# A change to a kernel

A Trainium2 kernel in raw Bass. Each change is traced through the code before it is run; then its result is given, and at the end why.

## The inputs

The reference program's inputs, by name, type and shape:

~~~text
L0_attn_in_features: float32 [2, 2048, 256]
L0_attn_q_proj_weight: float32 [256, 256]
L0_attn_k_proj_weight: float32 [256, 256]
L0_attn_v_proj_weight: float32 [256, 256]
L0_attn_o_proj_weight: float32 [256, 256]
L0_ffn_router_DE: float32 [256, 8]
L0_ffn_w_in_shared_FD: float32 [512, 256]
L0_ffn_w_out_shared_DF: float32 [256, 512]
L0_ffn_w_swiglu_FD: float32 [512, 256]
L0_ffn_w_in_eDF: float32 [8, 256, 512]
L0_ffn_w_swiglu_eDF: float32 [8, 256, 512]
L0_ffn_w_out_eFD: float32 [8, 512, 256]
L1_attn_W: float32 [512, 256]
L1_ffn_W1: float32 [1024, 256]
L1_ffn_b1: float32 [1024]
L1_ffn_W2: float32 [256, 1024]
L1_ffn_b2: float32 [256]
~~~

## The kernel

This version passes the check below. Parts that the changes do not touch are left out, as marked.

~~~python
from contextlib import ExitStack, contextmanager
import concourse.bass as bass
from concourse import mybir
F32 = mybir.dt.float32
F32R = mybir.dt.float32r
BF16 = mybir.dt.bfloat16
I32 = mybir.dt.int32
ALU = mybir.AluOpType
ACT = mybir.ActivationFunctionType
AX = mybir.AxisListType
P = 128
BATCH, SEQ, D = 2, 2048, 256
TOK = BATCH * SEQ
DC = D // P
TILES = TOK // P
TB = 4
BT = TB * P
BLOCKS = TOK // BT
HEADS, DH = 16, D // 16
HG = 4
GROUPS = HEADS // HG
# ... lines 22 to 27 left out
EXPERTS, TOP_K, FF = 8, 2, 512
FC = FF // P
D_FF = 4 * D
# ... lines 31 to 37 stand in the diff
    return handle
def sems(k, stem, names):
    return [sem(k, f"{stem}_{n}") for n in names.split()]
# ... lines 41 to 47 left out
            def _(pool):
                for handle in k["used"]:
                    pool.sem_clear(handle)
def wait_past(eng, sem, value):
    if not isinstance(value, int) or value > 0:
        eng.wait_ge(sem, value)
def hold(eng, k, sem, value):
    eng.wait_ge(sem, value)
    eng.sem_inc(k["passed"], 1)
def is_first(i):
    return isinstance(i, int) and i == 0
def is_last(i, count):
    return isinstance(i, int) and i == count - 1
def at_least(value):
    return max(value, 0) if isinstance(value, int) else value
def over_blocks(eng, count, body):
    for j in range(2):
        body(j, j, 0)
    if count > 4:
        with eng.Fori(1, count // 2 - 1) as n:
            for j in range(2):
                body(2 * n + j, j, n)
    for j in range(2):
        body(count - 2 + j, j, count // 2 - 1)
# ... lines 72 to 97 left out
def phase_constants(k):
    nc = k["nc"]
    made, picked = sems(k, "constants", "made picked")
    with nc.Block() as block:
        @block.gpsimd
        def _(pool):
# ... lines 104 to 109 left out
            pool.affine_select(out=k["causal"][:, :], in_=k["causal"][:, :], compare_op=ALU.is_ge, fill=-3.0e38,
                               base=0, pattern=[[-1, P]], channel_multiplier=1).then_inc(picked, 1)
            pool.affine_select(out=k["ident"][:, :], in_=k["ident"][:, :], compare_op=ALU.not_equal, fill=1.0,
                               base=0, pattern=[[-1, P]], channel_multiplier=1).then_inc(picked, 1)
            pool.affine_select(out=k["head_sel"][:, :], in_=k["head_sel"][:, :], compare_op=ALU.is_ge, fill=0.0,
                               base=0, pattern=[[-DH, P // DH]], channel_multiplier=1).then_inc(picked, 1)
            pool.wait_ge(picked, 3)
            pool.affine_select(out=k["head_sel"][:, :], in_=k["head_sel"][:, :], compare_op=ALU.is_ge, fill=0.0,
                               base=DH - 1, pattern=[[DH, P // DH]], channel_multiplier=-1).then_inc(picked, 1)
# ... lines 119 to 140 left out
        last = dve.tensor_scalar(out(t), w["X"][:, bass.ds(first + TB * b + t, 1), :], w["moments"][:, j, t, 0:1],
                                 w["rstd"][:, j, t:t + 1], ALU.subtract, ALU.mult)
    last.then_inc(w["xn_ok"], 1)
def phase_qkv(k):
    nc, io = k["nc"], k["io"]
    with ExitStack() as mem:
        def sb(name, shape, dt):
            return mem.enter_context(nc.sbuf_tensor(name, shape, dt))
        def ps(name, shape, dt=F32):
            return mem.enter_context(nc.psum_tensor(name, shape, dt))
# ... lines 151 to 153 left out
        xn = sb("xn1", [P, 2, TB, D], F32)
# ... lines 155 to 164 left out
        over = sb("over", [1, 2, 8], F32)
        zeros = sb("shift_zeros", [P, HEADS * TOK * 3 // P], BF16)
# ... lines 167 to 208 left out
            def _(pool):
                pool.memset(zeros[:, :].bitcast(I32), 0).then_inc(zero_ok, 1)
                pool.wait_ge(zero_ok, 1)
                pool.memset(k["first_stacks"][1][SHIFT_ROWS:P], 1.0).then_inc(zero_ok, 1)
                pool.wait_ge(zero_ok, 2)
                def body(i, j, n):
                    pool.wait_ge(part2_ok, i + 1)
                    wait_past(pool, parts_out[j], 48 * n)
                    pool.tensor_tensor(part3[:, j], rest[:, j], part2[:, j], ALU.subtract).then_inc(part3_ok, 1)
                over_blocks(pool, BLOCKS, body)
# ... lines 219 to 352 left out
    for slots, dst, m in ((Q_SLOTS, Q, 0), (K_SLOTS, K, 1)):
# ... lines 354 to 356 left out
def phase_shift(k):
    nc, io = k["nc"], k["io"]
    QT = SEQ // P
    with ExitStack() as mem:
        def sb(name, shape, dt):
            return mem.enter_context(nc.sbuf_tensor(name, shape, dt))
# ... lines 363 to 378 left out
            def _(sp):
                with where_unsafe(sp):
                    load_stacks(sp, io, 0, 0, Q[:, :, :], K[:, :, :], loaded)
                    with sp.Fori(0, GROUPS - 1) as g:
                        for b in range(BATCH):
                            hold(sp, k, scores_ok, EACH * (BATCH * g + b + 1))
                            load_stacks(sp, io, g + b, 1 - b, Q[:, :, :], K[:, :, :], loaded)
                    sp.wait_ge(scores_ok, EACH * (UNITS - 1))
                    load_stacks(sp, io, GROUPS - 1, 1, Q[:, :, :], K[:, :, :], loaded)
                    sp.wait_ge(loaded, 16 * 12 * UNITS)
# ... lines 389 to 449 left out
def phase_attention(k):
    nc, io = k["nc"], k["io"]
# ... lines 452 to 459 left out
    with ExitStack() as mem:
        def sb(name, shape, dt):
            return mem.enter_context(nc.sbuf_tensor(name, shape, dt))
# ... lines 463 to 472 left out
        ones_ok, zero_ok, v_ok, scores_ok, exp_ok, mask_ok, pv_ok, sums_ok, turned_ok, inv_ok, result_ok = sems(
            k, "attention", "ones_ok zero_ok v_ok scores_ok exp_ok mask_ok pv_ok sums_ok turned_ok inv_ok result_ok")
# ... lines 475 to 478 left out
            def load(eng, u, g, j):
                load_stacks(eng, io, g, j, Q[j], K[j], loaded[j])
                load_shifts(eng, u, j)
# ... lines 482 to 485 left out
                def store(u, j, n):
                    for q in range(SLICES):
                        hold(sp, k, result_ok, SLICES * u + q + 1 + 2)
                        to = io["attended"].rearrange("g b (s t p) c -> (g b) s p t c", p=P, t=TB)
                        sp.dma_start(to[bass.ds(u, 1), q].rearrange("o p t c -> p (o t) c"),
                                     result[:, q % 2].rearrange("p t h d -> p t (h d)")).then_inc(stored[q % 2], 16)
# ... lines 492 to 502 left out
            def _(pool):
                pool.memset(K[1][SHIFT_ROWS:P], 1.0).then_inc(ones_ok, 1)
                pool.wait_ge(ones_ok, 1)
                with pool.Fori(0, UNITS // 2) as n:
                    for j in range(2):
                        u = 2 * n + j
                        for g in DIAG:
                            off = TILE_LIST[g][2]
                            block_of = probs[:, g % PROB_BUFS, :, off:off + P]
                            hold(pool, k, exp_ok, 2 * NT * u + 2 * g + 2 + 2)
                            pool.affine_select(out=block_of, in_=block_of, compare_op=ALU.is_ge, fill=0.0, base=0,
                                               pattern=[[0, HG], [1, P]], channel_multiplier=-1).then_inc(mask_ok, 1)
            @block.scalar
            def _(act):
                act.sem_inc(exp_ok, 2)
                with act.Fori(0, UNITS // 2) as n:
                    for j in range(2):
                        u = 2 * n + j
                        for g, (q, t, off) in enumerate(TILE_LIST):
                            for p in range(2):
                                s = 2 * g + p
                                if p == 0:
                                    act.wait_ge(pv_ok, NT * u + g + 1)
                                act.wait_ge(scores_ok, 2 * NT * u + s + 1)
                                act.activation(probs[:, g % PROB_BUFS, 2 * p:2 * p + 2, off:BT],
                                               ps_s[:, s % SCORE_BUFS, :, off:BT], ACT.Exp).then_inc(exp_ok, 1)
# ... lines 529 to 620 left out
def phase_tokens(k):
    nc, io = k["nc"], k["io"]
    FULL = [P, TB, EXPERTS, EXPERTS]
    RANKS, PLACES, CHOSEN = 12, 6, 7
    with ExitStack() as mem:
        def sb(name, shape, dt):
            return mem.enter_context(nc.sbuf_tensor(name, shape, dt))
        def ps(name, shape, dt=F32):
            return mem.enter_context(nc.psum_tensor(name, shape, dt))
# ... lines 630 to 633 left out
        rows = sb("attended_rows", [P, 2, TB, GROUPS, HG * DH], F32)
        aT_hi, aT_lo = sb("aT_hi", [P, DC, BT], F32R), sb("aT_lo", [P, DC, BT], F32R)
        xn = sb("xn2", [P, 2, TB, D], F32)
# ... lines 637 to 645 left out
        before = sb("before", [P, P], BF16)
        ones = sb("ones_square", [P, P], BF16)
        region_int = sb("region_int", [P, EXPERTS], I32)
        region = sb("region", [P, EXPERTS], F32)
        base = sb("next_row", [P, EXPERTS], F32)
        place = sb("place", [P, TB, EXPERTS], F32)
        picked = sb("picked", [P, TOP_K, TB, EXPERTS], F32)
# ... lines 653 to 665 stand in the diff
        tile_row = sb("tile_row_f", [1, SLOT_TILES], F32)
        end_row = sb("end_row", [1, EXPERTS], I32)
        wi_hi, wi_lo = sb("w_in_hi", [P, DC, FF], F32R), sb("w_in_lo", [P, DC, FF], F32R)
        wg_hi, wg_lo = sb("w_swiglu_hi", [P, DC, FF], F32R), sb("w_swiglu_lo", [P, DC, FF], F32R)
        wo_hi, wo_lo = sb("w_out_hi", [P, FC, D], F32R), sb("w_out_lo", [P, FC, D], F32R)
# ... lines 671 to 684 stand in the diff
        ps_b = ps("ps_places", [P, TB + 1, EXPERTS])
        norm = layer_norm(k, mem, "ln2")
# ... lines 687 to 694 stand in the diff
        mid_ok, gated_ok, silu_ok, h_ok, hi_ok, lo_ok, s_ok, s_used = sems(
            k, "shared", "mid_ok gated_ok silu_ok h_ok hi_ok lo_ok s_ok s_used")
        with nc.Block() as block:
            @block.sync
            def _(sp):
                def load(i):
                    b, t0 = i * BT // SEQ, i * BT % SEQ
                    for g in range(GROUPS):
                        sp.dma_start(rows[:, i % 2, :, g, :],
                                     io["attended"][g, b, t0:t0 + BT, :].rearrange("(t p) c -> p t c", p=P)
                                     ).then_inc(rows_in[i % 2], 16)
                sp.dma_start(w_raw[:, :, :], io["wo"].rearrange("(c p) n -> p c n", p=P)).then_inc(w_in, 16)
                load(0)
                sp.dma_start(r_raw[:, :, :], io["router"].rearrange("(c p) n -> p c n", p=P)).then_inc(w_in, 16)
# ... lines 709 to 721 stand in the diff
                                             ).then_inc(k["experts_in"], 16)
                sp.wait_ge(pad_ok, 1)
                for e in range(EXPERTS):
                    at = sp.value_load(end_row[0:1, e:e + 1], min_val=e * REGION, max_val=e * REGION + TOK)
                    sp.dma_start(io["slots_in"][bass.ds(at, P), :], zeros[:, :]).then_inc(pads_out, 16)
                sp.wait_ge(spare_ok, 16)
                sp.wait_ge(pads_out, 16 * EXPERTS)
            @block.gpsimd
            def _(pool):
                pool.memset(zeros[:, :], 0.0).then_inc(made, 1)
                pool.memset(lower[:, :, :], 1.0).then_inc(made, 1)
                pool.memset(higher[:, :, :], 1.0).then_inc(made, 1)
                pool.memset(before[:, :], 1.0).then_inc(made, 1)
                pool.memset(ones[:, :], 1.0).then_inc(made, 1)
# ... lines 736 to 742 stand in the diff
                                   pattern=[[-1, EXPERTS], [1, EXPERTS]], channel_multiplier=0).then_inc(made, 1)
                pool.affine_select(out=before[:, :], in_=before[:, :], compare_op=ALU.is_gt, fill=0.0, base=0,
                                   pattern=[[1, P]], channel_multiplier=-1).then_inc(made, 1)
                def low(b, f):
                    pool.wait_ge(hi_ok, FC * b + f + 1)
                    pool.tensor_tensor(h_lo[:, f], h[:, f % 2], h_hi[:, f].bitcast(F32), ALU.subtract
                                       ).then_inc(lo_ok, 1)
                def scatter(b, s):
                    r, t = s % TOP_K, s // TOP_K
                    pool.wait_ge(scaled_ok, TOP_K * TB * b + s + 1)
                    pool.indirect_dma_start(
                        out=io["slots_in"],
                        out_offset=bass.IndirectOffsetOnAxis(ap=k["slot"][:, r, TB * b + t:TB * b + t + 1], axis=0),
                        in_=scaled[:, s, :], in_offset=None).then_inc(scattered, 16)
                for b in range(BLOCKS + 1):
                    left = list(range(TOP_K * TB)) if b else []
                    if b:
                        pool.wait_ge(place_step, PLACES * b)
# ... lines 761 to 767 left out
                pool.wait_ge(scattered, 16 * TOP_K * TILES)
            @block.scalar
            def _(act):
                def gates(b):
                    act.wait_ge(rank_step, RANKS * b + RANKS)
                    wait_past(act, scaled_ok, at_least(TOP_K * TB * b))
                    act.activation(gate[:, :, :], score_of[:, :, :], ACT.Sigmoid).then_inc(gate_ok, 1)
# ... lines 775 to 798 left out
            def _(dve):
# ... lines 800 to 806 left out
                def rank_block(b):
                    local = 0
                    def link(op):
                        nonlocal local
                        local += 1
                        op.then_inc(rank_step, 1)
                        dve.wait_ge(rank_step, RANKS * b + local)
# ... lines 814 to 829 left out
                def chosen_scores(b):
                    local = CHOSEN
                    def link(op):
                        nonlocal local
                        local += 1
                        op.then_inc(rank_step, 1)
                        dve.wait_ge(rank_step, RANKS * b + local)
# ... lines 837 to 840 left out
                    wait_past(dve, gate_ok, b)
                    link(dve.tensor_reduce(score_of[:, :, :], picked[:, :, :, :], AX.X, ALU.add))
                    assert local == RANKS
                def place_block(b):
                    local = 0
                    def link(op):
                        nonlocal local
                        local += 1
                        op.then_inc(place_step, 1)
                        dve.wait_ge(place_step, PLACES * b + local)
                    dve.wait_ge(counted, b + 1)
                    link(dve.tensor_tensor(place[:, :, :], ps_b[:, 0:TB, :],
                                           base[:, :].unsqueeze(1).to_broadcast([P, TB, EXPERTS]), ALU.add))
                    link(dve.tensor_tensor(base[:, :], base[:, :], ps_b[:, TB, :], ALU.add))
                    for r in range(TOP_K):
                        link(dve.tensor_tensor(picked[:, r], is_rank[:, r], place[:, :, :], ALU.mult))
                    link(dve.tensor_reduce(place_of[:, :, :], picked[:, :, :, :], AX.X, ALU.add))
                    link(dve.tensor_copy(k["slot"][:, :, bass.ds(TB * b, TB)], place_of[:, :, :]))
                    assert local == PLACES
# ... lines 860 to 868 stand in the diff
                    nonlocal table
                    table += 1
                    op.then_inc(table_step, 1)
                    dve.wait_ge(table_step, table)
                def make_tables():
                    dve.tensor_copy(end_row[:, :], base[0:1, :]).then_inc(pad_ok, 1)
                    link(dve.tensor_tensor(count[:, :], base[:, :], region[:, :], ALU.subtract))
                    link(dve.tensor_scalar(padded[:, :], count[:, :], float(P - 1), None, ALU.add))
# ... lines 877 to 892 stand in the diff
                    link(dve.tensor_tensor(passed_end[:, :, :], tile_start[:, :].unsqueeze(2).to_broadcast(table_shape),
                                           ends[0:1, :].unsqueeze(1).to_broadcast(table_shape), ALU.is_ge))
                    link(dve.tensor_reduce(expert[:, :], passed_end[:, :, :], AX.X, ALU.add))
                    link(dve.tensor_scalar(k["tile_expert"][:, :], expert[:, :], float(EXPERTS - 1), None, ALU.min))
                    link(dve.tensor_tensor(skipped[:, :, :], passed_end[:, :, :],
                                           unused[0:1, :].unsqueeze(1).to_broadcast(table_shape), ALU.mult))
                    link(dve.tensor_reduce(tile_row[:, :], skipped[:, :, :], AX.X, ALU.add))
                    link(dve.tensor_tensor(tile_row[:, :], tile_row[:, :], tile_start[:, :], ALU.add))
                    link(dve.tensor_scalar(k["tile_place"][:, :], tile_row[:, :], 1.0 / P, None, ALU.mult))
                def step(i, j, n):
# ... lines 903 to 919 left out
                    if live(i - 1):
                        for f in range(FC):
# ... lines 922 to 925 left out
                            dve.tensor_tensor(h[:, f % 2], silu[:, f % 2], ps_g[:, :], ALU.mult).then_inc(h_ok, 1)
# ... lines 927 to 933 left out
                    if isinstance(i, int) and i == 0:
                        for n, (raw, hi, lo) in enumerate(zip(s_raws, (wi_hi, wg_hi, wo_hi), (wi_lo, wg_lo, wo_lo))):
                            dve.wait_ge(s_high, n + 1)
                            dve.tensor_tensor(lo[:, :, :], raw, hi[:, :, :].bitcast(F32), ALU.subtract
                                              ).then_inc(s_split, 1)
                dve.sem_inc(s_used, 2)
                dve.wait_ge(w_in, 32)
# ... lines 941 to 947 stand in the diff
                over_steps(dve, step)
            @block.tensor
            def _(pe):
                def turn_a(i, j, n):
                    pe.wait_ge(rows_in[j], 16 * GROUPS * (n + 1))
                    wait_past(pe, x_turn["lo_ok"], at_least(DC * (i - 1)))
                    turn_block(pe, a_turn, i, lambda t, c: rows[:, j, t, 2 * c:2 * c + 2, :].rearrange("p g c -> p (g c)"))
# ... lines 955 to 970 left out
                def scores(i, j):
                    pe.wait_ge(x_turn["lo_ok"], DC * i + DC)
                    wait_past(pe, rank_step, at_least(RANKS * (i - 1) + 2))
# ... lines 974 to 1010 left out
                def step(i, j, n):
# ... lines 1012 to 1019 left out
                    if live(i - 1):
                        scores(i - 1, 1 - j)
                        if isinstance(i, int) and i == 1:
                            pe.wait_ge(s_split, 3)
# ... lines 1024 to 1029 left out
def phase_experts(k):
    nc, io = k["nc"], k["io"]
    with ExitStack() as mem:
        def sb(name, shape, dt):
            return mem.enter_context(nc.sbuf_tensor(name, shape, dt))
        def ps(name, shape, dt=F32):
            return mem.enter_context(nc.psum_tensor(name, shape, dt))
# ... lines 1037 to 1043 stand in the diff
        hT = sb("slot_hT", [P, FC, P], F32)
        y = sb("slot_y", [P, 2, D], F32)
        ps_x, ps_h, ps_y = ps("ps_xT", [P, DC, P]), ps("ps_hT", [P, FC, P]), ps("ps_slot_y", [P, D])
        ps_m, ps_g = ps("ps_slot_mid", [P, 2, FF]), ps("ps_slot_gated", [P, 2, FF])
        w_in = sem(k, "experts_w_in")
# ... lines 1049 to 1055 stand in the diff
                if (n % 3 == 2) == own:
                    eng.wait_ge(w_high, n + 1)
                    eng.tensor_tensor(lo, lo.bitcast(F32), hi.bitcast(F32), ALU.subtract).then_inc(w_low, 1)
        with nc.Block() as block:
            @block.sync
            def _(sp):
                src = io["slots_in"].rearrange("(s p) d -> s p d", p=P)
                def load(i, j):
                    at = sp.value_load(k["tile_place"][0:1, bass.ds(i, 1)], min_val=0, max_val=SLOTS // P - 1)
                    sp.dma_start(rows[:, j, :], src[bass.ds(at, 1)].rearrange("o p d -> p (o d)")
                                 ).then_inc(rows_in[j], 16)
                load(0, 0)
                load(1, 1)
                for e in range(EXPERTS):
# ... lines 1070 to 1087 stand in the diff
            def _(act):
                def turned(i, j):
                    act.wait_ge(x_ok, i + 1)
                    wait_past(act, gated_ok, i)
                    act.activation(xT_hi[:, :, :], ps_x[:, :, :], ACT.Copy).then_inc(x_high, 1)
                def result(i, j, n):
                    act.wait_ge(yps_ok, i + 1)
                    wait_past(act, y_out[j], 16 * n)
                    act.activation(y[:, j], ps_y[:, :], ACT.Copy).then_inc(y_ok, 1)
                def body(i, j, n):
                    act.wait_ge(mid_ok, i + 1)
                    wait_past(act, h_ok, i)
                    act.activation(silu[:, :], ps_m[:, j], ACT.Silu).then_inc(silu_ok, 1)
                    if not is_last(i, SLOT_TILES):
                        turned(i + 1, 1 - j)
                    if not is_first(i):
                        result(i - 1, 1 - j, n - (1 - j))
                act.wait_ge(k["experts_in"], 16 * 2 * EXPERTS)
                for hi, lo in halves:
                    act.activation(hi, lo.bitcast(F32), ACT.Copy).then_inc(w_high, 1)
# ... lines 1108 to 1111 left out
            def _(dve):
# ... lines 1113 to 1116 left out
                def x_rest(i, j):
                    dve.wait_ge(x_high, i + 1)
                    dve.tensor_tensor(xT_lo[:, :, :], ps_x[:, :, :], xT_hi[:, :, :].bitcast(F32), ALU.subtract).then_inc(x_low, 1)
                def body(i, j, n):
                    if not is_first(i):
                        turned(i - 1, 1 - j)
                    dve.wait_ge(silu_ok, i + 1)
                    dve.wait_ge(gated_ok, i + 1)
                    dve.tensor_tensor(h[:, :], silu[:, :], ps_g[:, j], ALU.mult).then_inc(h_ok, 1)
                    if not is_last(i, SLOT_TILES):
                        x_rest(i + 1, 1 - j)
# ... lines 1128 to 1132 left out
            def _(pe):
# ... lines 1134 to 1163 left out
                def body(i, j, n):
                    e = expert_of(i)
                    pe.wait_ge(x_low, i + 1)
                    wait_past(pe, h_ok, at_least(i - 1))
                    expand(i, j, e, ps_m, wi_hi, wi_lo, mid_ok)
                    if not is_first(i):
                        turn_h(i - 1, 1 - j)
                    expand(i, j, e, ps_g, wg_hi, wg_lo, gated_ok)
                    if not is_last(i, SLOT_TILES):
                        turn_x(i + 1, 1 - j, n + j)
                    if not is_first(i):
                        contract(i - 1, 1 - j)
# ... lines 1176 to 1180 left out
SEQ_TILES = SEQ // P
SEQ_BLOCKS = SEQ // BT
def phase_keys(k, b):
    nc, io = k["nc"], k["io"]
    with ExitStack() as mem:
        def sb(name, shape, dt):
            return mem.enter_context(nc.sbuf_tensor(name + str(b), shape, dt))
        def ps(name, shape, dt=F32):
            return mem.enter_context(nc.psum_tensor(name + str(b), shape, dt))
        w_raw = sb("kv_raw", [P, DC, 2 * D], F32)
        w_hi, w_lo = sb("kv_hi", [P, DC, 2 * D], F32R), sb("kv_lo", [P, DC, 2 * D], F32R)
        back = None if b else sb("back", [P, 2, TOP_K, TB, D], F32)
        xn = sb("xn3", [P, SEQ_BLOCKS, TB, D], F32)
        ps_t, ps_k, ps_v = ps("ps_x3", [P, DC, BT]), ps("ps_k3", [P, DC, BT]), ps("ps_v3", [P, TB, D])
        if b:
            size, gamma = sb("abs_sum", [P, 2], F32), sb("gamma", [P, 2], F32)
# ... lines 1197 to 1201 left out
        w_in, w_split, sum_ok, k_ok, k_hi, k_lo, v_ok, v_hi, v_lo = sems(
            k, f"keys{b}", "w_in w_split sum_ok k_ok k_hi k_lo v_ok v_hi v_lo")
        back_in = [sems(k, f"back_in{b}_{n}", "even odd") for n in range(TOP_K)]
        mlp_in, size_ok, summed, ones_ok, gamma_ok = sems(k, f"ternary{b}", "mlp_in size_ok summed ones_ok gamma_ok")
        T0 = b * SEQ_TILES
        def v_rest(eng, i):
            for g in range(2):
                eng.wait_ge(v_hi, 2 * i + g + 1)
                t = TB * i + 2 * g
                full = v_raw[:, g] if b else ps_v[:, 2 * g:2 * g + 2, :]
                eng.tensor_tensor(k["v_lo"][:, t:t + 2, :], full, k["v_hi"][:, t:t + 2, :].bitcast(F32), ALU.subtract).then_inc(v_lo, 1)
# ... lines 1213 to 1219 stand in the diff
            @block.gpsimd
            def _(pool):
                def residual(i):
                    x = k["X"][:, T0 + TB * i:T0 + TB * i + TB, :]
                    pool.wait_ge(norm["xn_ok"], i + 1)
                    pool.tensor_tensor(x, x, xn[:, i], ALU.add).then_inc(k["residual_ok"], 1)
# ... lines 1226 to 1247 stand in the diff
                    high_parts(act, x_turn, i, lambda c: k["qT_hi"][:, c, i * BT:(i + 1) * BT])
                norm_root(act, norm, 0, 0)
                q_high(0)
                norm_root(act, norm, 1, 1)
                for i in range(SEQ_BLOCKS):
# ... lines 1253 to 1269 left out
                if b:
                    act.wait_ge(mlp_in, 32)
                    for m in range(2):
                        if m:
                            act.wait_ge(size_ok, m)
                        act.activation(absolute[:, :], k["mlp_raw"][m].rearrange("p c n -> p (c n)"), ACT.Abs,
                                       accum_out=size[:, m:m + 1]).then_inc(size_ok, 1)
            @block.vector
            def _(dve):
                def normed(i):
                    j = i % 2
# ... lines 1281 to 1287 stand in the diff
                    norm_apply(dve, norm, i, j, lambda t: xn[:, i, t:t + 1, :], T0)
                def split():
# ... lines 1290 to 1301 left out
                for i in range(SEQ_BLOCKS):
                    at = slice(i * BT, (i + 1) * BT)
                    for c in range(DC):
                        dve.wait_ge(k_hi, DC * i + c + 1)
                        dve.tensor_tensor(k["kT_lo"][:, c, at], ps_k[:, c], k["kT_hi"][:, c, at].bitcast(F32),
                                          ALU.subtract).then_inc(k_lo, 1)
# ... lines 1308 to 1313 left out
                if b:
                    dve.wait_ge(summed, 1)
                    dve.tensor_scalar(gamma[:, :], ps_g[:, :], 1.0 / (D * D_FF), EPS, ALU.mult, ALU.add).then_inc(gamma_ok, 1)
                    dve.wait_ge(gamma_ok, 1)
                    for n, sign in enumerate((0.5, -0.5)):
                        dve.tensor_scalar(k["half_gamma"][:, n, :], gamma[:, :], sign, None, ALU.mult).then_inc(gamma_ok, 1)
            @block.tensor
            def _(pe):
# ... lines 1322 to 1345 left out
                if b:
                    pe.wait_ge(ones_ok, 1)
                    pe.wait_ge(size_ok, 2)
                    pe.matmul(ps_g[:, :], ones[:, :], size[:, :], start=True, stop=True).then_inc(summed, 1)
CUTS = SEQ_TILES // 4
CUT = D * D_FF // P // CUTS
def phase_attend(k, b):
    nc, io = k["nc"], k["io"]
    with ExitStack() as mem:
        def sb(name, shape, dt):
            return mem.enter_context(nc.sbuf_tensor(name + str(b), shape, dt))
        def ps(name, shape, dt=F32):
            return mem.enter_context(nc.psum_tensor(name + str(b), shape, dt))
# ... lines 1359 to 1366 left out
        back = None if b else sb("next_back", [P, TOP_K, SEQ_TILES, D], F32)
        ps_s, ps_t, ps_o = ps("ps_s3", [P, SEQ]), ps("ps_p3", [P, 2, TB, P]), ps("ps_o3", [P, 2, BT])
        s_ok, masked_ok, chunk_ok, top_ok, neg_ok, exp_ok = sems(
            k, f"attend{b}", "s_ok masked_ok chunk_ok top_ok neg_ok exp_ok")
        t_ok, hi_ok, lo_ok, pv_ok, total_ok, inv_ok, used_ok = sems(
# ... lines 1372 to 1375 left out
        back_in = [] if b else sems(k, "next_rows_in", "first second third fourth")
        T0 = b * SEQ_TILES
        PARTS = [(q, g, min(TB, q + 1 - g)) for q in range(SEQ_TILES) for g in range(0, q + 1, TB)]
# ... lines 1379 to 1405 stand in the diff
                    m, at = n // 2 // CUTS, n // 2 % CUTS * CUT
                    raw = k["mlp_raw"][m].rearrange("p c n -> p (c n)")[:, at:at + CUT]
# ... lines 1408 to 1416 left out
                def soften(q):
                    for n in OF[q]:
                        _, g, m = PARTS[n]
                        dve.wait_ge(s_ok, n + 1)
                        if n == OF[q][-1]:
                            diag = ps_s[:, q * P:(q + 1) * P]
                            dve.tensor_tensor(diag, diag, k["causal"][:, :], ALU.add).then_inc(masked_ok, 1)
# ... lines 1424 to 1426 left out
                    dve.wait_ge(chunk_ok, OF[q][-1] + 1)
                    dve.tensor_reduce(top[:, q:q + 1], chunk_top[:, q, 0:len(OF[q])], AX.X, ALU.max).then_inc(top_ok, 1)
                    dve.wait_ge(top_ok, q + 1)
                    dve.tensor_scalar(neg_top[:, q:q + 1], top[:, q:q + 1], -1.0, None, ALU.mult).then_inc(neg_ok, 1)
                def lows(n):
                    dve.wait_ge(hi_ok, n + 1)
                    m = PARTS[n][2]
                    dve.tensor_tensor(pT_lo[:, n % 2, 0:m], ps_t[:, n % 2, 0:m], pT_hi[:, n % 2, 0:m].bitcast(F32),
                                      ALU.subtract).then_inc(lo_ok, 1)
# ... lines 1436 to 1456 left out
            def _(act):
# ... lines 1458 to 1466 left out
                def high(n):
# ... lines 1468 to 1523 left out
def phase_mlp(k):
    nc, io = k["nc"], k["io"]
    FC4 = D_FF // P
    with ExitStack() as mem:
        def sb(name, shape, dt):
            return mem.enter_context(nc.sbuf_tensor(name, shape, dt))
        def ps(name, shape, dt=F32):
            return mem.enter_context(nc.psum_tensor(name, shape, dt))
# ... lines 1532 to 1534 left out
        xn = sb("xn4", [P, 2, TB, D], F32)
# ... lines 1536 to 1544 left out
        y_out = sems(k, "y_out", "even odd")
        with nc.Block() as block:
            @block.sync
            def _(sp):
                sp.dma_start(b1[:, :], io["b1"]).then_inc(b_in, 16)
                sp.dma_start(b2[:, :], io["b2"].to_broadcast([P, D])).then_inc(b_in, 16)
                out = io["out"].rearrange("(n p) d -> p n d", p=P)
                for i in range(BLOCKS):
                    sp.wait_ge(y_ok, 2 * i + 2)
                    sp.dma_start(out[:, TB * i:TB * i + TB, :], y[:, i % 2]).then_inc(y_out[i % 2], 16)
                for j in range(2):
                    sp.wait_ge(y_out[j], 16 * (BLOCKS // 2))
            @block.gpsimd
            def _(pool):
                def body(i, j, n):
                    for f in range(FC4):
                        at = FC4 * i + f
                        pool.wait_ge(h_ok, at + 1)
                        pool.tensor_tensor(h_lo[:, j, f], h[:, f % 2], h_hi[:, j, f].bitcast(F32), ALU.subtract
                                           ).then_inc(lo_ok, 1)
                over_blocks(pool, BLOCKS, body)
            @block.scalar
            def _(act):
# ... lines 1568 to 1570 left out
                def body(i, j, n):
                    if not is_last(i, BLOCKS):
                        norm_root(act, norm, i + 1, 1 - j)
                    wait_past(act, yps_ok, at_least(2 * (i - 1)))
                    for f in range(FC4):
                        act.wait_ge(hps_ok, FC4 * i + f + 1)
                        act.activation(h_hi[:, j, f], ps_h[:, f % 3], ACT.Relu, bias=b1[:, f:f + 1]).then_inc(hi_ok, 1)
                        if f == 6 and not is_last(i, BLOCKS):
                            high_parts(act, x_turn, i + 1, lambda c: xT_hi[:, 1 - j, c])
                over_blocks(act, BLOCKS, body)
            @block.vector
            def _(dve):
# ... lines 1583 to 1593 left out
                def body(i, j, n):
# ... lines 1595 to 1620 left out
            def _(pe):
# ... lines 1622 to 1636 left out
                def body(i, j, n):
# ... lines 1638 to 1653 left out
def program(nc, io):
    io = dict(io)
    def scratch(name, shape, dt):
        return nc.dram_tensor(name, shape, dt, kind="Internal").ap()
# ... lines 1658 to 1665 stand in the diff
        k["X"] = ctx.enter_context(nc.sbuf_tensor("X", [P, TILES, D], F32))
        k["ident"] = ctx.enter_context(nc.sbuf_tensor("ident", [P, P], F32))
        k["causal"] = ctx.enter_context(nc.sbuf_tensor("causal", [P, P], F32))
        k["head_sel"] = ctx.enter_context(nc.sbuf_tensor("head_sel", [P, P // DH], BF16))
# ... lines 1670 to 1676 stand in the diff
            k["V"] = mem.enter_context(nc.sbuf_tensor("V", [P, GROUPS, TILES, HG, DH + 1], F32))
            k["first_stacks"] = [mem.enter_context(nc.sbuf_tensor(name, [P, HG, SEQ], BF16)) for name in ("Q_even", "K_even")]
            k["loaded"] = sems(k, "unit_loaded", "even odd")
# ... lines 1680 to 1683 left out
        with ExitStack() as mem, semaphores(k):
            k["we_in"] = mem.enter_context(nc.sbuf_tensor("we_in", [P, EXPERTS, DC, FF], F32R))
            k["we_swiglu"] = mem.enter_context(nc.sbuf_tensor("we_swiglu", [P, EXPERTS, DC, FF], F32R))
# ... lines 1687 to 1689 left out
        k["mlp_ternary"] = [ctx.enter_context(nc.sbuf_tensor("w1_ternary", [P, DC, D_FF], F32R))[:, :, :],
                            ctx.enter_context(nc.sbuf_tensor("w2_ternary", [P, D_FF // P, D], F32R))[:, :, :]]
        with semaphores(k):
            for b in range(BATCH):
              with ExitStack() as mem:
                  def sb(name, shape, dt=F32R):
                      return mem.enter_context(nc.sbuf_tensor(name + str(b), shape, dt))
# ... lines 1697 to 1725 left out
    io = {name: nc.dram_tensor(name, a.shape, mybir.dt.from_np(a.dtype), kind="ExternalInput").ap()
          for name, a in arrays.items()}
# ... lines 1728 to 1731 left out
~~~

## The check

Each version is built for the chip and then run in the instruction-level simulator with its race detector on. The run must end, and the outputs must be finite and agree with the reference within bounds. A version can fail by a data race, a semaphore race, a deadlock, NaN or inf, wrong values, a read of memory that it has not written, or a refusal by the build. The simulator fills memory that was never written with NaN and refuses most reads of bytes that still belong to an earlier tile.

## Change 1, to the kernel above

~~~diff
--- before.py
+++ after.py
@@ -31,7 +31,7 @@
 SLOT_TILES = TOP_K * TOK // P + EXPERTS
 REGION = TOK + P
 SLOTS = EXPERTS * REGION + EXPERTS * P
-OUT_SLOTS = SLOT_TILES * P
+ROW = D + 1
 def sem(k, name):
     handle = k["sem_ctx"].enter_context(k["nc"].semaphore(name))
     k["used"].append(handle)
@@ -653,13 +653,15 @@
         place_of = sb("place_of", [P, TOP_K, TB], F32)
         score_of = sb("score_of", [P, TOP_K, TB], F32)
         gate = sb("gate", [P, TOP_K, TB], F32)
-        scaled = sb("scaled_rows", [P, TOP_K * TB, D], F32)
+        scaled = sb("scaled_rows", [P, TOP_K * TB, ROW], F32)
+        home_int = sb("home_row_int", [P, TB, TOP_K], I32)
+        spare_int = sb("spare_row_int", [P, 1], I32)
         count = sb("count", [P, EXPERTS], F32)
         padded = sb("padded_int", [P, EXPERTS], I32)
         room = sb("room", [P, EXPERTS], F32)
         ends = sb("ends", [P, EXPERTS], F32)
         unused = sb("unused_rows", [P, EXPERTS], F32)
-        zeros = sb("zero_row", [P, D], F32)
+        zeros = sb("zero_row", [P, ROW], F32)
         start_int = sb("tile_start_int", [1, SLOT_TILES], I32)
         tile_start = sb("tile_start", [1, SLOT_TILES], F32)
         expert = sb("tile_expert_f", [1, SLOT_TILES], F32)
@@ -671,14 +673,10 @@
         silu = sb("silu", [P, 2, BT], F32)
         h = sb("h_shared", [P, 2, BT], F32)
         w_raw = silu[:, 0, :].rearrange("p (c n) -> p c n", c=DC)
-        s_raws = (h[:, :, :], scaled[:, 0:4, :].rearrange("p s d -> p (s d)").rearrange("p (c n) -> p c n", c=DC),
-                  scaled[:, 4:8, :])
-        moved, out_row, moved_sum = (silu[:, :, :].rearrange("p n t -> p (n t)")[:, at:at + size] for at, size in (
-            (0, TOP_K * TILES * (EXPERTS - 1)), (512, TOP_K * TILES), (512 + TOP_K * TILES, TOP_K * TILES)))
-        moved = moved.rearrange("p (s e) -> p s e", e=EXPERTS - 1)
         passed_end, skipped = (a[0:1, :, :].rearrange("p n t -> p (n t)")[:, 0:SLOT_TILES * EXPERTS].rearrange(
             "p (s e) -> p s e", e=EXPERTS) for a in (silu, h))
         h_hi, h_lo = sb("h_hi", [P, FC, BT], F32R), sb("h_lo", [P, FC, BT], F32R)
+        s_raws = (h[:, :, :], k["we_swiglu"][:, EXPERTS - 1].bitcast(F32), xn[:, 1])
         ps_t, ps_y = ps("ps_turned", [P, DC, BT]), ps("ps_rows", [P, TB, D])
         ps_m, ps_g = ps("ps_mid", [P, BT]), ps("ps_gated", [P, BT])
         ps_r = ps("ps_router", [P, TB, 2, EXPERTS])
@@ -687,8 +685,8 @@
         a_turn, x_turn = turner(k, "a_turn", ps_t), turner(k, "x2_turn", ps_t)
         w_in, w_split, y_ok, added_ok, r_ok, r_used = sems(k, "out_projection", "w_in w_split y_ok added_ok r_ok r_used")
         rows_in = sems(k, "rows_in", "even odd")
-        made, rank_step, chosen_ok, counted, place_step, gate_ok, scaled_ok = sems(
-            k, "route", "made rank_step chosen_ok counted place_step gate_ok scaled_ok")
+        made, tagged, rank_step, counted, place_step, gate_ok, scaled_ok = sems(
+            k, "route", "made tagged rank_step counted place_step gate_ok scaled_ok")
         table_step, spare_ok, pad_ok, pads_out = sems(k, "table", "table_step spare_ok pad_ok pads_out")
         scattered = sem(k, "scattered")
         s_in, s_high, s_split = sems(k, "shared", "w_in w_high w_split")
@@ -709,13 +707,14 @@
                 load(1)
                 for name, raw in zip(("w_in_shared", "w_swiglu", "w_out_shared"), s_raws):
                     sp.dma_start(raw, io[name].rearrange("(c p) n -> p c n", p=P)).then_inc(s_in, 16)
-                sp.wait_ge(made, 1)
+                sp.wait_ge(tagged, 1)
                 sp.dma_start(io["slots_in"][EXPERTS * REGION:SLOTS, :].rearrange("(n p) d -> p n d", p=P),
-                             zeros[:, :].unsqueeze(1).to_broadcast([P, EXPERTS, D])).then_inc(spare_ok, 16)
+                             zeros[:, :].unsqueeze(1).to_broadcast([P, EXPERTS, ROW])).then_inc(spare_ok, 16)
                 for i in range(2, BLOCKS):
                     sp.wait_ge(a_turn["ps_ok"], i - 1)
                     load(i)
                     if i == 3:
+                        sp.wait_ge(s_split, 3)
                         for name, w in (("w_in_e", k["we_in"]), ("w_swiglu_e", k["we_swiglu"])):
                             for e in range(EXPERTS):
                                 sp.dma_start(w[:, e].bitcast(F32), io[name][e].rearrange("(c p) f -> p c f", p=P)
@@ -736,7 +735,10 @@
                 pool.iota(region_int[:, :], pattern=[[REGION, EXPERTS]], base=0, channel_multiplier=0).then_inc(made, 1)
                 pool.iota(start_int[:, :], pattern=[[P, SLOT_TILES]], base=0,
                           channel_multiplier=0).then_inc(made, 1)
-                pool.wait_ge(made, 7)
+                pool.iota(home_int[:, :, :], pattern=[[P, TB], [TOK, TOP_K]], base=-BT, channel_multiplier=1
+                          ).then_inc(made, 1)
+                pool.iota(spare_int[:, :], pattern=[[0, 1]], base=TOP_K * TOK, channel_multiplier=1).then_inc(made, 1)
+                pool.wait_ge(made, 9)
                 pool.affine_select(out=lower[:, :, :], in_=lower[:, :, :], compare_op=ALU.is_gt, fill=0.0, base=0,
                                    pattern=[[1, EXPERTS], [-1, EXPERTS]], channel_multiplier=0).then_inc(made, 1)
                 pool.affine_select(out=higher[:, :, :], in_=higher[:, :, :], compare_op=ALU.is_ge, fill=0.0, base=0,
@@ -860,9 +862,12 @@
                 def scale_rows(b, j):
                     dve.wait_ge(gate_ok, b + 1)
                     wait_past(dve, scattered, 16 * TOP_K * TB * b)
+                    dve.wait_ge(tagged, b + 2)
+                    homes = scaled[:, :, D:ROW]
+                    dve.tensor_scalar(homes, homes, float(BT), None, ALU.add).then_inc(tagged, 1)
                     for s in range(TOP_K * TB):
                         r, t = s % TOP_K, s // TOP_K
-                        dve.tensor_scalar(scaled[:, s, :], xn[:, j, t, :], gate[:, r, t:t + 1], None,
+                        dve.tensor_scalar(scaled[:, s, 0:D], xn[:, j, t, :], gate[:, r, t:t + 1], None,
                                           ALU.mult).then_inc(scaled_ok, 1)
                 table = 0
                 def link(op):
@@ -877,16 +882,6 @@
                     link(dve.tensor_scalar(padded[:, :], padded[:, :], -P, None, ALU.bitwise_and))
                     link(dve.tensor_copy(room[:, :], padded[:, :]))
                     link(dve.tensor_scalar(unused[:, :], room[:, :], -1.0, float(REGION), ALU.mult, ALU.add))
-                    slots = k["slot"][:, :, :].rearrange("p r t -> p (r t)")
-                    slot_shape = [P, TOP_K * TILES, EXPERTS - 1]
-                    link(dve.tensor_copy(out_row[:, :], slots))
-                    link(dve.tensor_tensor(moved[:, :, :], out_row[:, :].unsqueeze(2).to_broadcast(slot_shape),
-                                           region[:, 1:EXPERTS].unsqueeze(1).to_broadcast(slot_shape), ALU.is_ge))
-                    link(dve.tensor_tensor(moved[:, :, :], moved[:, :, :],
-                                           unused[:, 0:EXPERTS - 1].unsqueeze(1).to_broadcast(slot_shape), ALU.mult))
-                    link(dve.tensor_reduce(moved_sum[:, :], moved[:, :, :], AX.X, ALU.add))
-                    link(dve.tensor_tensor(out_row[:, :], out_row[:, :], moved_sum[:, :], ALU.subtract))
-                    link(dve.tensor_copy(k["out_slot"][:, :, :].rearrange("p r t -> p (r t)"), out_row[:, :]))
                     link(dve.tensor_tensor_scan(ends[:, :], room[:, :], zeros[:, 0:EXPERTS], 0.0, ALU.add, ALU.add))
                     dve.wait_ge(lo_ok, FC * BLOCKS)
                     table_shape = [1, SLOT_TILES, EXPERTS]
@@ -941,7 +936,10 @@
                 split_weights(dve, w_raw[:, :, :], w_hi[:, :, :], w_lo[:, :, :], w_split, 0)
                 split_weights(dve, r_raw[:, :, :], router[:, :, 0, :], router[:, :, 1, :], w_split, 2)
                 a_low(0)
-                dve.wait_ge(made, 10)
+                dve.wait_ge(made, 12)
+                dve.tensor_copy(zeros[:, D:ROW], spare_int[:, :]).then_inc(tagged, 1)
+                dve.tensor_copy(scaled[:, :, D:ROW], home_int[:, :, :].rearrange("p t r -> p (t r)").unsqueeze(2)
+                                ).then_inc(tagged, 1)
                 dve.tensor_copy(region[:, :], region_int[:, :])
                 dve.tensor_copy(base[:, :], region_int[:, :])
                 link(dve.tensor_copy(tile_start[:, :], start_int[:, :]))
@@ -1037,7 +1035,8 @@
         wi_lo, wg_lo = k["we_in"], k["we_swiglu"]
         wi_hi, wg_hi = sb("we_in_hi", [P, EXPERTS, DC, FF], F32R), sb("we_swiglu_hi", [P, EXPERTS, DC, FF], F32R)
         wo = sb("we_out", [P, EXPERTS, FC, D], F32)
-        rows = sb("slot_rows", [P, 2, D], F32)
+        rows = sb("slot_rows", [P, 2, ROW], F32)
+        home = sb("home_row", [P, 2, 1], I32)
         xT_hi, xT_lo = sb("slot_xT_hi", [P, DC, P], F32R), sb("slot_xT_lo", [P, DC, P], F32R)
         silu = sb("slot_silu", [P, FF], F32)
         h = sb("slot_h", [P, FF], F32)
@@ -1049,7 +1048,7 @@
         rows_in, y_out = sems(k, "slot_rows_in", "even odd"), sems(k, "slot_y_out", "even odd")
         x_ok, x_high, x_low, mid_ok, gated_ok, silu_ok, h_ok, hps_ok, hT_ok, yps_ok, y_ok = sems(
             k, "slot", "x_ok x_high x_low mid_ok gated_ok silu_ok h_ok hps_ok hT_ok yps_ok y_ok")
-        w_high, w_low = sems(k, "experts_split", "high low")
+        w_high, w_low, home_ok = sems(k, "experts", "w_high w_low home_ok")
         halves = [(hi[:, e], lo[:, e]) for e in range(EXPERTS) for hi, lo in ((wi_hi, wi_lo), (wg_hi, wg_lo))]
         def low_weights(eng, own):
             for n, (hi, lo) in enumerate(halves):
@@ -1070,18 +1069,25 @@
                     sp.dma_start(wo[:, e], io["w_out_e"][e].rearrange("(c p) f -> p c f", p=P)).then_inc(w_in, 16)
                 with sp.Fori(0, SLOT_TILES // 2 - 1) as n:
                     for j in range(2):
+                        sp.wait_ge(home_ok, 2 * n + j + 1)
                         hold(sp, k, x_ok, 2 * n + j + 1)
                         load(2 * n + j + 2, j)
             @block.gpsimd
             def _(pool):
                 low_weights(pool, True)
-                dst = io["slots_out"].rearrange("(s p) d -> s p d", p=P)
-                def store(i, j, n):
+                def find_home(i, j, n):
+                    pool.wait_ge(rows_in[j], 16 * n + 16)
+                    wait_past(pool, y_out[j], 16 * n)
+                    pool.tensor_copy(home[:, j], rows[:, j, D:ROW]).then_inc(home_ok, 1)
+                def body(i, j, n):
+                    if not is_last(i, SLOT_TILES):
+                        find_home(i + 1, 1 - j, n + j)
+                    pool.wait_ge(home_ok, i + 1)
                     hold(pool, k, y_ok, i + 1)
-                    pool.dma_start(dst[bass.ds(i, 1)].rearrange("o p d -> p (o d)"), y[:, j, :]).then_inc(y_out[j], 16)
-                with pool.Fori(0, SLOT_TILES // 2) as n:
-                    for j in range(2):
-                        store(2 * n + j, j, n)
+                    pool.indirect_dma_start(out=io["routed"], out_offset=bass.IndirectOffsetOnAxis(ap=home[:, j], axis=0),
+                                            in_=y[:, j, :], in_offset=None).then_inc(y_out[j], 16)
+                find_home(0, 0, 0)
+                over_blocks(pool, SLOT_TILES, body)
                 for j in range(2):
                     pool.wait_ge(y_out[j], 16 * (SLOT_TILES // 2))
             @block.scalar
@@ -1213,7 +1219,18 @@
         with nc.Block() as block:
             @block.sync
             def _(sp):
+                def load(i):
+                    for r in range(TOP_K):
+                        sp.dma_start(back[:, i % 2, r], io["routed"][TOK * r:TOK * r + TOK, :].rearrange(
+                            "(n p) d -> p n d", p=P)[:, T0 + TB * i:T0 + TB * i + TB, :]).then_inc(back_in[r][i % 2], 16)
+                if not b:
+                    load(0)
                 sp.dma_start(w_raw[:, :, :], io["w_kv"].rearrange("(c p) n -> p c n", p=P)).then_inc(w_in, 16)
+                if not b:
+                    load(1)
+                    for i in range(2, SEQ_BLOCKS):
+                        sp.wait_ge(sum_ok, 2 * i - 2)
+                        load(i)
                 if b:
                     for m, name in enumerate(("w1", "w2")):
                         sp.dma_start(k["mlp_raw"][m], io[name].rearrange("(c p) n -> p c n", p=P)).then_inc(mlp_in, 16)
@@ -1226,22 +1243,9 @@
                 if b:
                     pool.memset(ones[:, :], 1.0).then_inc(ones_ok, 1)
                 for i in range(SEQ_BLOCKS):
+                    residual(i)
                     if b:
-                        residual(i)
                         v_rest(pool, i)
-                        continue
-                    if i >= 2:
-                        pool.wait_ge(sum_ok, 2 * i - 2)
-                    for r in range(TOP_K):
-                        for t in range(TB):
-                            T = T0 + TB * i + t
-                            pool.indirect_dma_start(
-                                out=back[:, i % 2, r, t, :], out_offset=None, in_=io["slots_out"],
-                                in_offset=bass.IndirectOffsetOnAxis(ap=k["out_slot"][:, r, T:T + 1], axis=0)
-                            ).then_inc(back_in[r][i % 2], 16)
-                if not b:
-                    for i in range(SEQ_BLOCKS):
-                        residual(i)
             @block.scalar
             def _(act):
                 def q_high(i):
@@ -1281,7 +1285,7 @@
                     x = k["X"][:, T0 + TB * i:T0 + TB * i + TB, :]
                     if not b:
                         for r in range(TOP_K):
-                            dve.wait_ge(back_in[r][j], 16 * TB * (i // 2 + 1))
+                            dve.wait_ge(back_in[r][j], 16 * (i // 2 + 1))
                             dve.tensor_tensor(x, x, back[:, j, r], ALU.add).then_inc(sum_ok, 1)
                             dve.wait_ge(sum_ok, 2 * i + r + 1)
                     norm_measure(dve, norm, i, j, T0)
@@ -1379,27 +1383,24 @@
         OF = [[n for n, part in enumerate(PARTS) if part[0] == q] for q in range(SEQ_TILES)]
         with nc.Block() as block:
             if not b:
+                @block.sync
+                def _(sp):
+                    for i in range(SEQ_BLOCKS):
+                        sp.wait_ge(pv_ok, OF[TB * i // 2][-1] + 1)
+                        for r in range(TOP_K):
+                            at = T0 + SEQ_TILES + TB * i
+                            sp.dma_start(back[:, r, TB * i:TB * i + TB, :], io["routed"][TOK * r:TOK * r + TOK, :].rearrange(
+                                "(n p) d -> p n d", p=P)[:, at:at + TB, :]).then_inc(back_in[i], 16)
                 @block.gpsimd
                 def _(pool):
-                    def gather(t):
-                        for r in range(TOP_K):
-                            T = T0 + SEQ_TILES + t
-                            pool.indirect_dma_start(
-                                out=back[:, r, t, :], out_offset=None, in_=io["slots_out"],
-                                in_offset=bass.IndirectOffsetOnAxis(ap=k["out_slot"][:, r, T:T + 1], axis=0)
-                            ).then_inc(back_in[t // TB], 16)
                     def add(i):
-                        pool.wait_ge(back_in[i], 16 * TOP_K * TB)
+                        pool.wait_ge(back_in[i], 16 * TOP_K)
                         x = k["X"][:, T0 + SEQ_TILES + TB * i:T0 + SEQ_TILES + TB * i + TB, :]
                         for r in range(TOP_K):
                             pool.tensor_tensor(x, x, back[:, r, TB * i:TB * i + TB, :], ALU.add).then_inc(summed, 1)
                             pool.wait_ge(summed, TOP_K * i + r + 1)
-                    for t in range(SEQ_TILES):
-                        pool.wait_ge(pv_ok, OF[min(t, SEQ_TILES - TB)][-1] + 1)
-                        gather(t)
-                        if t > TB and t % TB == 1:
-                            add(t // TB - 1)
-                    add(SEQ_BLOCKS - 1)
+                    for i in range(SEQ_BLOCKS):
+                        add(i)
             @block.vector
             def _(dve):
                 def ternary(n):
@@ -1658,8 +1659,8 @@
     io["qk"] = scratch("qk_parts", (3, BATCH, 2, GROUPS, HG * DH, SEQ), BF16)
     io["shift"] = scratch("shift_parts", (3, GROUPS, BATCH, HG, SEQ), BF16)
     io["attended"] = scratch("attended", (GROUPS, BATCH, SEQ, HG * DH), F32)
-    io["slots_in"] = scratch("slots_in", (SLOTS, D), F32)
-    io["slots_out"] = scratch("slots_out", (OUT_SLOTS, D), F32)
+    io["slots_in"] = scratch("slots_in", (SLOTS, ROW), F32)
+    io["routed"] = scratch("routed_rows", (TOP_K * TOK + P, D), F32)
     with ExitStack() as ctx:
         k = {"nc": nc, "io": io}
         k["passed"], k["residual_ok"] = (ctx.enter_context(nc.semaphore(name)) for name in ("passed", "residual_ok"))
@@ -1670,7 +1671,6 @@
         k["eps"] = ctx.enter_context(nc.sbuf_tensor("eps", [P, 1], F32))
         k["unsafe"] = ctx.enter_context(nc.sbuf_tensor("unsafe", [1, 1], I32))
         k["slot"] = ctx.enter_context(nc.sbuf_tensor("slot", [P, TOP_K, TILES], I32))
-        k["out_slot"] = ctx.enter_context(nc.sbuf_tensor("out_slot", [P, TOP_K, TILES], I32))
         k["tile_expert"] = ctx.enter_context(nc.sbuf_tensor("tile_expert", [1, SLOT_TILES], I32))
         k["tile_place"] = ctx.enter_context(nc.sbuf_tensor("tile_place", [1, SLOT_TILES], I32))
         with ExitStack() as mem, semaphores(k):
~~~

### Trace

1. Hunks in order.
- Constants: `OUT_SLOTS` goes and `ROW = D + 1` = 257 arrives.
- Token tiles: `scaled` and `zeros` widen to 257 columns; `home_int` and `spare_int` are new.
- Aliases: `s_raws` moves from `scaled` to `we_swiglu[:, 7]` and `xn[:, 1]`; `moved`, `out_row`, `moved_sum` go.
- Semaphores: `chosen_ok` goes, `tagged` comes.
- SP: waits on `tagged`, and on `s_split` before the expert loads.
- Pool: two iotas, with `made` counts 9 and 12.
- `scale_rows`: adds 512 to the home column, block by block.
- Tables: the `out_slot` computation is removed.
- Experts: `rows` widens; `home` and `home_ok` are new; the store becomes an indirect scatter into `routed`.
- Keys and attend: indirect gathers become plain SP loads of `routed`.
- Program: `slots_in` becomes (SLOTS, 257), `routed` has 8192 + 128 rows, `k["out_slot"]` goes.

2. Do the `made` counts hold? Five memsets and two iotas gave 7. Two more iotas give 9, and three affine selects give 12, which is what DVE awaits. DVE's copies therefore follow the zero memset and both iotas. SP's `tagged >= 1` follows the first DVE copy, so the whole zero row is ready for the spare DMA. Counts agree.

3. Can SP stall at `tagged`? DVE first needs `w_in` 32, the weight splits and `a_low(0)`. SP has already issued `load(0)`, `load(1)`, both weight loads and the three shared loads. The printed lines show nothing else that DVE needs from SP before `load(2)`.

4. Home arithmetic. `home_int` = p + 128t + 4096r - 512, flattened (t r), matching `s % TOP_K`, `s // TOP_K`. Initial `tagged` is 2. Block 0 waits for 2 and adds 512; block 1 waits for 3; block 7 waits for 9. Each add first awaits `scattered` 128*b, so earlier scatters have read the column. Scatter awaits `scaled_ok`, raised by later DVE instructions; the Trainium skill's VectorE queue is strict FIFO, and its same-engine stale-read warning is met by the `tagged` wait. The values are exact in fp32.

5. Are the new raw buffers safe? Shapes: `w_swiglu` is [128, 2, 512], `w_out_shared` is [128, 4, 256] = `xn[:, 1]`. Expert 7's slice is overwritten only after `sp.wait_ge(s_split, 3)`, and each split awaits `s_high`, so the ScalarE reads are over too. For `xn[:, 1]`, the split sits at the end of DVE step 0. The place of `norm_apply` for block 1 is in lines left out, so no fault can be drawn there.

6. Removed table links. They were DVE-local, writing `silu` aliases and `out_slot`. The remaining alias use in `silu` and `h` follows `dve.wait_ge(lo_ok, FC * BLOCKS)`. No printed reader of `out_slot` survives. SBUF growth is tens of bytes, against 256 bytes freed.

7. Slot rows. Padding DMAs copy `zeros`, whose last column is 8192 + p. Real tokens have homes 0..8191, each once, so all rows read later get written. The maximum index 8319 fits 8320 rows. Unused tiles read the spare region, whose rows also carry 8192 + p. Within one tile, pad values come from consecutive p and do not repeat, as the repeated-index rule of indirect scatter demands.

8. Row reloads in experts. `find_home(i + 1, 1 - j, n + j)`: i=0 gives tile 1, `rows_in[1] >= 16`; i=1 gives tile 2, `rows_in[0] >= 32`; i=70 gives tile 71, `rows_in[1] >= 576`. SP reloads a buffer after both `home_ok` and `x_ok` for the old tile. Pool needs tile i+1's rows, which depend on tile i-1's home and PE's `x_ok`, not on store i. No cycle. The fp32 to int32 Pool copy stays in SBUF, and the store awaits `home_ok`.

9. Different stores share the 128 dump rows 8192..8319. Are they ordered? The Trainium skill gives no order between two DMAs on one queue; only the completion semaphore orders them. In `body(i)`, `find_home(i + 1)` runs before store i and awaits `y_out[1-j] >= 16*(n+j)`. For i=2 that is `y_out[1] >= 16`, store 1. For i=3 it is `y_out[0] >= 32`, stores 0 and 2. For i=70 it is `y_out[1] >= 560`, which includes store 69. So store i follows store i-1 throughout this range.

10. The last trip differs: i=71, j=1, n=35. `if not is_last(i, SLOT_TILES)` is false, so no `find_home(72)` and no wait for `y_out[0]` at 576. Store 71 awaits `home_ok >= 72` and `y_ok >= 72`. ScalarE's result 71 awaits `y_out[1] >= 560`, store 69; result 70 awaits `y_out[0] >= 560`, store 68. `hold` only increments `passed`. Nothing awaits store 70 before store 71 is issued; the two `y_out` waits to 576 come afterwards.

11. Do those two overlap? 8192 chosen rows over 8 experts use at most 71 tiles, so tile 71 is always spare and writes all of 8192..8319. Tile 70 is spare when 70 or fewer tiles are used; otherwise it is the tail tile, normally with pads starting at 8192. Both scatters then write the same DRAM rows with no order. Nobody reads them, so the values are harmless, but the accesses conflict.

12. Keys. `back_in` gets one DMA per r, hence 16*(i//2+1). Reuse at i=2 awaits `sum_ok >= 2`, at i=3 `>= 4`. Token order 128n + p equals the home order.

13. Attend. SP waits use OF[0], OF[2], OF[4], OF[6]; each `back_in[i]` gets two DMAs and `add` awaits 32. The destination slices are disjoint.

14. The arithmetic, shapes and waits otherwise close, and outputs should be right if the run ends. The one open conflict is the unordered pair of final scatters, 70 and 71, on the dump rows. Whether the detector resolves indirect DRAM addresses is not shown, so a pass remains plausible; the printed lines favour a data race.

Verdict before the run: it fails with a data race (chance of passing: 49 in 100).

### Result

The version failed with a data race.

~~~text
RaceCondition: Single-core race (core 0)
WRITE(routed_rows) without proper synchronization with prior op WRITE(routed_rows) that updates slot_y_out_even to 576, but this WRITE only waited on slot_y_out_even >= 560. Both are SDMA packets (numbered per (queue, engine) ring, over the whole run, in the order their producers registered them): prior is packet #134 on SWDGE queue 0 (qPoolDynamic) engine 0; current is packet #135 on SWDGE queue 0 (qPoolDynamic) engine 0: same ring (engine 0), but no packet from #134 up to (not including) #135 carries DMB or WB, and a bit on the later packet itself orders nothing before it. Remedy: DMB or WB  [cut]
Prior Instruction I-8015 :  PL DMACopy out=[dt.float32@routed_rows_set:[[256, 8320], [1, 256]]] in=[dt.float32@slot_y_set:[[512, 128], [1, 256]], dt.int32@home_row_set:[[2, 128], [1, 1]], R[Pool_last_index_8013]] queue=qPoolDynamic mode=Copy oob_is_err=True cce_op=AluOpType.bypass single_packet=False ant_dge_precooked=False  update:S[slot_y_out_even]+=16
Current Instruction I-8021 :  PL DMACopy out=[dt.float32@routed_rows_set:[[256, 8320], [1, 256]]] in=[dt.float32@slot_y_set+256:[[512, 128], [1, 256]], dt.int32@home_row_set+1:[[2, 128], [1, 1]], R[Pool_last_index_8019]] queue=qPoolDynamic mode=Copy oob_is_err=True cce_op=AluOpType.bypass single_packet=False ant_dge_precooked=False  update:S[slot_y_out_odd]+=16
~~~

## Trying a fix

Step 10 found it. Prior I-8015, which raises slot_y_out_even to 576, is store 70; current I-8021 is store 71, ordered only past 560, store 68. The last trip needs the wait that find_home supplies in every other trip after the first: y_out[1 - j] at 16 * (n + j).

~~~diff
--- before.py
+++ after.py
@@ -1083,4 +1083,6 @@
                     if not is_last(i, SLOT_TILES):
                         find_home(i + 1, 1 - j, n + j)
+                    else:
+                        pool.wait_ge(y_out[1 - j], 16 * (n + j))
                     pool.wait_ge(home_ok, i + 1)
                     hold(pool, k, y_ok, i + 1)
~~~

At i = 71, j = 1 and n = 35, so Pool awaits y_out[0] >= 576 before issuing store 71. Store 70 is issued already and its result needs nothing from store 71, so no cycle arises. No space or semaphore total changes. The remaining risk is a fault in the rewritten loads of phase_keys or phase_attend that the stop in phase_experts hid; their printed counts close, which favours a pass. Chance of passing: 84 in 100.

The patched version passed the check.

The run confirms that the added wait orders store 71 after store 70 and that no later fault shows under this check; the patched version was not run on a chip. The patch cures the fault for the check. It gives up only the overlap of the last two scatters. Moving the `y_out` wait out of `find_home` into `body` would also do, if every trip after the first reaches it before the call of `find_home`, since the wait also keeps `home[:, 1 - j]` from being overwritten while store i-1 may still read it.

## Why change 1 failed

The rule that decides the case is on the Trainium skill's DMA page: a shared ring or queue does not order the writes of two DMAs, and the ordering that a kernel author has is a wait for the earlier DMA's full completion count. Before the change these lines needed no such wait, because each `store(i, j, n)` wrote its own tile of `slots_out`; the shared dump rows of `routed` came with the change.

On a chip. Only the checker objects to this; by the code and the pages no harm to the result on a chip follows (not run).

The trace in hindsight. The forecast of a data race was right. Step 10 decided it: the last trip omits the wait for 576; step 11 supplied the shared rows.

Step 10's "result 71 awaits `y_out[1] >= 560`" rests on a call in left-out lines; it concerns the odd semaphore, and the conclusion about store 70 does not depend on it. Step 5 left the place of block 1's `norm_apply` open; the patched version keeps that alias and passes, so it is no fault under this check.

Step 14's doubt whether the detector resolves indirect addresses stays open: the message prints the whole 8320-row extent, yet the rows really do overlap. The trace named no second fault, and the run of the patched version showed none.

To carry over. When scatters share dump rows and are ordered only by a wait inside a prefetch helper, check the trip that skips the prefetch: the last store may no longer await the completion of the one before it.
